# A change to a kernel

A Trainium2 kernel in raw Bass. Each change is traced through the code before it is run; then its result is given, and at the end why.

## The inputs

From the reference program:

~~~python
kernel_name = 'mk_prb_d1_jaxref_r4_2d5e0e'
~~~

The reference program's inputs, by name, type and shape:

~~~text
L0_attn_x: float32 [2, 2048, 512]
L0_attn_Wq: float32 [16, 32, 32]
L0_attn_Wdkv: float32 [16, 128, 32]
L0_attn_Wuk: float32 [16, 128, 32]
L0_attn_Wuv: float32 [16, 128, 32]
L0_attn_ln_g: float32 [16, 128]
L0_attn_ln_b: float32 [16, 128]
L0_attn_Wo_h: float32 [16, 32, 32]
L0_attn_Wo: float32 [512, 512]
L0_attn_bo: float32 [512]
L0_ffn_gate_w: float32 [512, 8]
L0_ffn_gate_b: float32 [8]
L0_ffn_expert_w: float32 [8, 512, 512]
L0_ffn_expert_b: float32 [8, 512]
~~~

## The kernel

This version passes the check below. Parts that the changes do not touch are left out, as marked.

~~~python
import numpy as np
import concourse.bass as bass
from concourse import mybir
from contextlib import ExitStack
def layer_kernel(nc, x, Wq, Wdkv, Wuk, Wuv, ln_g, ln_b, Wo_h, Wo, bo,
                 gate_w, gate_b, expert_w, expert_b, out):
    f32, f16, u32, i32 = mybir.dt.float32, mybir.dt.float16, mybir.dt.uint32, mybir.dt.int32
    ALU, ACT, AX = mybir.AluOpType, mybir.ActivationFunctionType, mybir.AxisListType.X
    ds = bass.ds
    B, S, E = x.shape
    H, L, HD = Wdkv.shape
    NE = gate_w.shape[1]
    P = 128
    KB = E // P
    HK = P // HD
    CH = 512
    CT = CH // P
    NC = S // CH
    ST = S // P
    BH = B * H
    V1 = HD + 1
    SCALE = 1.0 / float(L) ** 0.5
    WS = 256.0
    TOP = 2
    NT = B * ST
    PT = -(-(NT * TOP + NE - 1) // 2) * 2
# ... lines 27 to 31 left out
    q_dram = nc.dram_tensor("q_pieces", (2, BH * HD, S), f16, kind="Internal").ap()
    k_dram = nc.dram_tensor("k_pieces", (2, BH * HD, S), f16, kind="Internal").ap()
    v_dram = nc.dram_tensor("v_rows", (BH, P, ST, V1), f32, kind="Internal").ap()
    xn_dram = nc.dram_tensor("xn_rows", (NT * P, 2 * E), f16, kind="Internal").ap()
    id_dram = nc.dram_tensor("token_of_place", (P * PT, 1), u32, kind="Internal").ap()
    y_dram = nc.dram_tensor("expert_rows", (PT * P, E), f32, kind="Internal").ap()
    ctx = ExitStack()
    with ctx:
# ... lines 40 to 43 left out
        arena1 = sb("arena1", [P, 16384], f32)
        arena2 = sb("arena2", [P, 10304], f32)
        w_hi = sb("w_hi", [P, NE, KB * E], f16)
        w_lo = sb("w_lo", [P, NE, KB * E], f16)
        eb_bc = sb("eb_bc", [P, NE, E], f32)
        comb_hl = sb("comb_hl", [P, 2, KB, E], f16)
        bo_bc = sb("bo_bc", [P, E], f32)
        bv_bc = sb("bv_bc", [P, E], f32)
        ident = sb("ident", [P, P], f32)
        ident16 = sb("ident16", [P, P], f16)
        tri = sb("tri", [P, P], f32)
        bk = sb("bk", [P, KB], f32)
        gw_hl = sb("gw_hl", [P, KB, 2, NE], f16)
        gw_raw = sb("gw_raw", [P, KB, NE], f32)
        gb_bc = sb("gb_bc", [P, NE], f32)
# ... lines 59 to 63 left out
        chosen = sb("chosen", [P, TOP, NT, NE], f16)
        place = sb("place", [P, TOP, NT], u32)
        place_at = sb("place_at", [P, TOP, NT], u32)
# ... lines 67 to 69 left out
        token_id = sb("token_id", [P, NT], u32)
        cur = sb("cur", [P, 2 * TOP], u32)
        cur_id = sb("cur_id", [P, AHEAD_G], u32)
        ids = sb("ids", [P, PT], u32)
        x_g0 = sb("x_g0", [P, 2 * E], f16)
        def carve(arena):
            at = [0]
            def take(n, dt=f32):
                w = n if dt == f32 else n // 2
                a = arena[:, at[0]:at[0] + w]
                at[0] += w
                assert at[0] <= arena.shape[1], at[0]
# ... lines 82 to 93 stand in the diff
        bdo = t0(KB * P).rearrange("p (k c) -> p k c", k=KB)
        wo_raw = t0(4 * E).rearrange("p (n c) -> p n c", n=4)
        wo_t = t0(KB * E).rearrange("p (k c) -> p k c", k=KB)
        tA = carve(arena2)
        q_hi, q_lo, k_hi, k_lo = (tA(KB * CH, f16).rearrange("p (k s) -> p k s", k=KB) for _ in range(4))
        v_st = [tA(CT * H * V1).rearrange("p (h t f) -> p h t f", t=CT, h=H) for _ in range(2)]
        stage = [tA(E) for _ in range(2)]
        tA = carve(arena1)
        x_in = [tA(CT * E).rearrange("p (t c) -> p t c", t=CT) for _ in range(2)]
        xn = tA(CT * E).rearrange("p (t c) -> p t c", t=CT)
        x16 = tA(CT * 2 * E, f16).rearrange("p (t z c) -> p t z c", t=CT, z=2)
        xT = [tA(2 * KB * P, f16).rearrange("p (z k c) -> p z k c", z=2, k=KB) for _ in range(2)]
# ... lines 106 to 111 stand in the diff
        stats = sb("stats", [P, CT, 6], f32)
        mv = sb("mv", [P, CT, 2], f32)
        sd4 = sb("sd4", [P, CT], f32)
        rs4 = sb("rs4", [P, CT], f32)
        lg = sb("lg", [P, CT, NE], f32)
        top8 = sb("top8", [P, CT, 8], f32)
        idx8 = sb("idx8", [P, CT, 8], u32)
        idxf = sb("idxf", [P, CT, 8], f32)
        attn = arena1[:, :].rearrange("p (t g d) -> p t g d", t=ST, g=BH)
        tB = carve(arena2)
        probs = [tB(2 * CH) for _ in range(4)]
        q_st = [tB(S, f16) for _ in range(2)]
        k_st = [tB(S, f16) for _ in range(2)]
        v_sb = [tB(ST * V1).rearrange("p (j f) -> p j f", j=ST) for _ in range(2)]
# ... lines 126 to 130 left out
        half_b = sb("half_b", [P, CT, V1], f32)
        whole = sb("whole", [P, CT, V1], f32)
# ... lines 133 to 137 left out
        r_int = tR(NT * TOP).bitcast(i32)
        r_int2 = tR(NT * TOP).bitcast(i32)
        r_f = tR(NT * TOP)
        r_exp = tR(PT)
        r_ones = tR(NT)
        ones16 = tR(P, f16)
        tD = carve(arena2)
        xg_T = [tD(2 * KB * P, f16).rearrange("p (z k c) -> p z k c", z=2, k=KB) for _ in range(2)]
        y_sb = [tD(E) for _ in range(2)]
        xc = [tD(E) for _ in range(B)]
        o16 = [tD(2 * E, f16).rearrange("p (z c) -> p z c", z=2) for _ in range(B)]
        oT = [tD(2 * KB * P, f16).rearrange("p (z k c) -> p z k c", z=2, k=KB) for _ in range(B)]
        acc = [tD(E) for _ in range(B)]
        y_g = [[tD(E) for _ in range(TOP)] for _ in range(B)]
        x_g = [x_g0[:, :]] + [y_g[q // 2][q % 2].bitcast(f16) for q in range(1, AHEAD_G)]
# ... lines 153 to 159 stand in the diff
            "k_ps kh_done kl_done vv_ps v_done lg_done dve_rows dve_gates x_out0 x_out1 q_out0 q_out1 k_out0 k_out1 v_out0 v_out1 "
            "ld0 ld1 b_zero s1_ps s1_done mx_done m_ps m_done s2_ps exp_done pv_done ot_done tr_ps norm_done dveB "
            "counted cnt_ps cnt_done placed dveR id_zero id_done ids_in "
            "cur_done xg_in0 xg_in1 xg_in2 xg_in3 gt_ps gT_done z_ps half_done y_done y_st0 y_st1 "
            "xc_in0 xc_in1 o_hi_done o_lo_done otp_ps oT_done proj_ps yg_in0 yg_in1 gather_at acc_done out_done0 out_done1 dveE dve_z"
        ).split()}
        def linker(engine, semaphore, base=0):
            n = [0]
            def link(ins):
                n[0] += 1
                ins.then_inc(semaphore, 1)
                engine.wait_ge(semaphore, count(base + n[0]))
            return link, n
# ... lines 173 to 175 left out
        def count(n):
            return n + START
# ... lines 178 to 180 left out
        def wait_stored(engine):
            for h in range(2):
# ... lines 183 to 185 left out
                engine.wait_ge(s[f"v_out{h}"], count(16 * NC))
# ... lines 187 to 236 left out
            if k < S1_FROM:
                return [(0, EARLY + 2 * k), (0, EARLY + 2 * k + 1)]
            return [(1, 2 * (k - S1_FROM)), (1, 2 * (k - S1_FROM) + 1)]
        CHUNK_END = {max(n for n, pc in enumerate(PIECES) if pc[0] // CT == c): c for c in range(NC)}
        def slot_max_rows(k):
            done = slot_pieces(k - 1) if k else []
            return [(ahead, CHUNK_END[n]) for ahead, n in done if n in CHUNK_END]
        assert 2 * (NU - S1_FROM) == EARLY and (NP_ - 1) // 2 * 2 + 1 == NP_ - 1
        @block.sync
        def _(sp):
            start(sp, 0)
# ... lines 248 to 260 stand in the diff
                at = ahead_tile(i, p, 1, more)
                if at:
                    n, u, tl, ii = at
                    sp.wait_ge(s["stage_free"], count(n - 1))
                    sp.dma_start(stage[tl % 2], ew_v[:, ds(ii * B + u, 1), tl, :].rearrange("p e o -> p (e o)")
                                 ).then_inc(s[f"stage_in{tl % 2}"], 16)
                at = ahead_tile(i, p, ROWS_AHEAD - 1, more)
                if at and at[2] == CT - 1 and more:
                    n, u, tl, ii = at
                    sp.wait_ge(s["xn_done"], count(n + 1))
                    sp.dma_start(x_in[u], x_v[u][:, ds((ii + 1) * CT, CT), :]).then_inc(s[f"x_in{u}"], 16)
                at = ahead_tile(i, p, 0, more)
                if at and at[2] % 2:
                    n, u, tl, ii = at
                    h = tl // 2
                    sp.wait_ge(s["kl_done"], count(n + 1))
                    for z, a in enumerate((k_hi, k_lo)):
                        sp.dma_start(k_v[z][u][:, :, ds(ii * CH + h * 2 * P, 2 * P)],
                                     a[:, :, h * 2 * P:(h + 1) * 2 * P]).then_inc(s[f"k_out{h}"], 16)
                    if tl == CT - 1:
                        sp.wait_ge(s["v_done"], count(n + 1))
                        sp.dma_start(v_v[u][:, :, ds(ii * (CT * V1), CT * V1)],
                                     v_st[u].rearrange("p h t f -> p h (t f)")).then_inc(s[f"v_out{u}"], 16)
                at = ahead_tile(i, p, ROWS_AHEAD, more)
                if at and at[2] % 2:
                    n, u, tl, ii = at
                    h = tl // 2
                    sp.wait_ge(s["xl_done"], count(n + 1))
                    sp.dma_start(xn_v[u][:, ds(ii * CT + h * 2, 2), :],
                                 x16[:, h * 2:h * 2 + 2].rearrange("p t z c -> p t (z c)")).then_inc(s[f"x_out{h}"], 16)
                at = ahead_tile(i, p, QUERIES_AHEAD, more)
                if at and at[2] % 2:
                    n, u, tl, ii = at
                    h = tl // 2
                    sp.wait_ge(s["ql_done"], count(n + 1))
                    for z, a in enumerate((q_hi, q_lo)):
                        sp.dma_start(q_v[z][u][:, :, ds(ii * CH + h * 2 * P, 2 * P)],
                                     a[:, :, h * 2 * P:(h + 1) * 2 * P]).then_inc(s[f"q_out{h}"], 16)
            run_tiles(sp, step)
            wait_stored(sp)
            def load_head(bh, u):
                for st, dram, order in ((q_st[u], q_dram, (0, 0, 1)), (k_st[u], k_dram, (0, 1, 0))):
                    for g, z in enumerate(order):
                        sp.dma_start(st[HD * g:HD * (g + 1), :], dram[z][ds(bh * HD, HD), :]).then_inc(s[f"ld{u}"], 16)
                sp.dma_start(v_sb[u], v_dram[ds(bh, 1), :, :, :].rearrange("o r j f -> (o r) j f")).then_inc(s[f"ld{u}"], 16)
            sp.wait_ge(s["stage_free"], count(NT))
            load_head(0, 0)
            load_head(1, 1)
            with sp.Fori(0, BH // 2 - 1) as it:
                for u in range(2):
                    sp.wait_ge(s["pv_done"], count(NU * (it * 2 + u + 1)))
                    load_head(it * 2 + u + 2, u)
            with sp.Fori(0, PT // 2) as i:
                for u in range(2):
                    sp.wait_ge(s["y_done"], count(i * 2 + u + 1))
                    sp.dma_start(y_dram[ds((i * 2 + u) * P, P), :], y_sb[u]).then_inc(s[f"y_st{u}"], 16)
            def residual(i, u):
                sp.dma_start(xc[u], xc_v[u][ds(i, 1), :, :].rearrange("t p d -> (t p) d")).then_inc(s[f"xc_in{u}"], 16)
            def result(i, u):
                sp.wait_ge(s["acc_done"], count(i * B + u + 1))
                sp.dma_start(out_v[u][ds(i, 1), :, :].rearrange("t p d -> (t p) d"), acc[u]).then_inc(s[f"out_done{u}"], 16)
            for u in range(B):
                residual(0, u)
            with sp.Fori(0, ST - 1) as i:
# ... lines 325 to 329 left out
            for w in range(B):
                sp.wait_ge(s[f"out_done{w}"], count(16 * ST))
        @block.gpsimd
        def _(pool):
            g = nc.gpsimd
            start(pool, 1)
            link, _n = linker(pool, s["pool_link"])
            for t in (bdq, bdk, bdg, bdv, bdo):
                g.memset(t, 0.0)
            g.memset(ws_col[:], WS)
            g.memset(later[:], 0.0)
            g.memset(deny[:], 0.0)
            link(g.memset(eps[:], EPS))
            g.memset(ident[:], 0.0)
            g.memset(ident16[:], 0.0)
            g.memset(center, -1.0 / L)
            link(g.memset(tri[:], 0.0))
            g.sem_inc(s["zeroed"], 1)
# ... lines 348 to 350 left out
            link(g.memset(zero_ids[:], 0))
            g.affine_select(out=upper[:], in_=upper[:], compare_op=ALU.is_gt, fill=0.0, base=0,
                            pattern=[[1, P]], channel_multiplier=-1)
            for m in (ident, ident16):
                g.affine_select(out=m[:], in_=m[:], compare_op=ALU.not_equal, fill=1.0, base=0,
                                pattern=[[-1, P]], channel_multiplier=1)
            g.affine_select(out=center, in_=center, compare_op=ALU.not_equal, fill=1.0 - 1.0 / L, base=0,
# ... lines 358 to 362 left out
            g.affine_select(out=later[:], in_=later[:], compare_op=ALU.is_ge, fill=-FAR, base=0,
                            pattern=[[-P, 2], [1, 2 * P]], channel_multiplier=-1).then_inc(s["consts"], 1)
            base = _n[0]
            def step(i, p, more):
                at = ahead_tile(i, p, 0, more)
                if at:
# ... lines 369 to 372 left out
                    lnk(g.tensor_tensor(w, w, ws_col[:].to_broadcast([P, E]), ALU.mult))
                    hi = w_hi[:, ds(ii * B + u, 1), tl * E:(tl + 1) * E].rearrange("p e c -> p (e c)")
                    lo = w_lo[:, ds(ii * B + u, 1), tl * E:(tl + 1) * E].rearrange("p e c -> p (e c)")
                    lnk(g.tensor_copy(hi, w))
                    g.tensor_tensor(lo, w, hi, ALU.subtract).then_inc(s["stage_free"], 1)
                    assert cnt[0] == 2
                at = ahead_tile(i, p, QUERIES_AHEAD, more)
                if at:
# ... lines 381 to 383 left out
                    g.tensor_tensor(xr[tl % 2].rearrange("p (h d) -> p h d", h=H), xn[:, tl, :].rearrange("p (h d) -> p h d", h=H),
                                    rs[tl % 2][:].unsqueeze(2).to_broadcast([P, H, HD]), ALU.mult).then_inc(s["xr_done"], 1)
# ... lines 386 to 390 left out
            with pool.Fori(0, NT) as i:
                g.tensor_copy(cur[:, 0:TOP], place_at[:, :, ds(i, 1)].rearrange("p k o -> p (k o)"))
                g.tensor_copy(cur_id[:, 0:1], token_id[:, ds(i, 1)])
                g.drain()
                for k in range(TOP):
                    g.indirect_dma_start(out=id_dram, out_offset=bass.IndirectOffsetOnAxis(ap=cur[:, k:k + 1], axis=0),
                                         in_=cur_id[:, 0:1], in_offset=None).then_inc(s["id_done"], 16)
                pool.wait_ge(s["id_done"], (i + 1) * (16 * TOP))
            pool.wait_ge(s["id_done"], 16 * TOP * NT)
# ... lines 400 to 418 left out
            with pool.Fori(0, ST) as i:
                for u in range(B):
                    n = i * B + u
                    pool.wait_ge(s["acc_done"], count(n - 1))
                    g.tensor_copy(cur[:, TOP * u:TOP * (u + 1)],
                                  place[:, :, ds(i + u * ST, 1)].rearrange("p k o -> p (k o)")).then_inc(s["cur_done"], 1)
                    pool.wait_ge(s["cur_done"], count(PT + n + 1))
                    pool.sem_inc(s["gather_at"], 1)
                    for k in range(TOP):
                        g.indirect_dma_start(out=y_g[u][k], out_offset=None, in_=y_dram,
                                             in_offset=bass.IndirectOffsetOnAxis(ap=cur[:, TOP * u + k:TOP * u + k + 1], axis=0)
                                             ).then_inc(s[f"yg_in{u}"], 16)
        @block.scalar
        def _(act):
            a = nc.scalar
            start(act, 2)
# ... lines 435 to 447 stand in the diff
            def spread(chunk):
                act.wait_ge(s["mv_done"], count(chunk + 1))
                a.activation(sd4[:], mv[:, :, 1], ACT.Sqrt, bias=eps[:]).then_inc(s["sd4_done"], 1)
            def step(i, p, more):
                at = ahead_tile(i, p, 0, more)
                if at:
                    n, u, tl, ii = at
                    act.wait_ge(s["tr2_ps"], count(n + 1))
                    act.wait_ge(s["vv_ps"], count(n - 1))
                    a.activation(xrT[tl % 2].rearrange("p k c -> p (k c)"), PS[:, 4, :], ACT.Copy).then_inc(s["xrt_done"], 1)
                at = ahead_tile(i, p, ROWS_AHEAD, more)
                if at:
# ... lines 460 to 463 left out
                    a.activation(x16[:, tl, 0], xn[:, tl], ACT.Copy).then_inc(s["xh_done"], 1)
                at = ahead_tile(i, p, QUERIES_AHEAD, more)
                if at:
# ... lines 467 to 469 left out
                    a.activation(q_hi[:, :, tl * P:(tl + 1) * P], PS[:, 1, :].rearrange("p (k c) -> p k c", k=KB), ACT.Copy,
                                 scale=1.0 / WS).then_inc(s["qh_done"], 1)
                at = ahead_tile(i, p, TURN_AHEAD, more)
                if at:
# ... lines 474 to 476 left out
                    a.activation(xT[tl % 2].rearrange("p z k c -> p (z k c)"), PS[:, 2:4, :].rearrange("p z c -> p (z c)"),
                                 ACT.Copy).then_inc(s["xt_done"], 1)
                at = ahead_tile(i, p, QUERIES_AHEAD, more)
                if at:
                    n, u, tl, ii = at
                    act.wait_ge(s["var_done"], count(n + 1))
                    act.wait_ge(s["rs_done"], count(n - 1))
                    a.activation(sd[tl % 2][:], var[tl % 2][:], ACT.Sqrt, bias=eps[:], scale=1.0 / WS).then_inc(s["sd_done"], 1)
                at = ahead_tile(i, p, 0, more)
                if at:
                    n, u, tl, ii = at
                    act.wait_ge(s["k_ps"], count(n + 1))
                    act.wait_ge(s[f"k_out{tl // 2}"], count((ii * B + u) * 32))
                    for k in range(KB):
# ... lines 491 to 496 stand in the diff
            spread(0)
            run_tiles(act, step)
            def max_row(sh, w, c):
                act.wait_ge(s["m_ps"], count(sh * NC + c + 1))
                a.activation(q_st[w][3 * HD:3 * HD + 1, c * CH:(c + 1) * CH], PS[3 * HD:3 * HD + 1, 7, :],
                             ACT.Copy).then_inc(s["m_done"], 1)
            def heads(it, more, span):
                for kk in span:
                    if kk < 2 * NU or more:
                        c, j, (wa, wb), off, _m = UNITS[kk % NU]
                        act.wait_ge(s["s2_ps"], count(it * (2 * NU) + kk + 1))
                        act.wait_ge(s["pv_done"], count(it * (2 * NU) + kk - 3))
                        z = PS[:, 2 + 2 * (kk % 2):4 + 2 * (kk % 2), :].rearrange("p a s -> p (a s)")
                        a.activation(probs[kk % 4][:, 0:off + wb], z[:, 0:off + wb], ACT.Exp,
                                     scale=SCALE).then_inc(s["exp_done"], 1)
                        u, k = divmod(kk, NU)
# ... lines 513 to 516 left out
                    if 0 <= pk < 2 * NU and pk % NU in LAST:
# ... lines 518 to 520 left out
                        a.activation(ot[q % 2][0:2 * HD + V1, :], PS[0:2 * HD + V1, 6, :], ACT.Copy).then_inc(s["ot_done"], 1)
# ... lines 522 to 527 left out
            def turned(n, u):
                act.wait_ge(s["gt_ps"], count(n + 1))
                act.wait_ge(s["z_ps"], count(n - 1))
                a.activation(xg_T[u].rearrange("p z k c -> p (z k c)"),
                             PS[:, 4 + 2 * u:6 + 2 * u, :].rearrange("p z c -> p (z c)"), ACT.Copy).then_inc(s["gT_done"], 1)
# ... lines 533 to 535 left out
            def first_piece(i, u):
                n = i * B + u
                act.wait_ge(s["otp_ps"], count(n - 1))
                a.activation(o16[u][:, 0].rearrange("p (h d) -> p h d", h=H),
                             attn[:, ds(i, 1), u * H:(u + 1) * H, :].rearrange("p t h d -> p (t h) d"),
                             ACT.Copy).then_inc(s["o_hi_done"], 1)
            def turned_heads(n, u):
                act.wait_ge(s["otp_ps"], count(n + 1))
                act.wait_ge(s["proj_ps"], count(n - 1))
                a.activation(oT[u].rearrange("p z k c -> p (z k c)"),
                             PS[:, 4 + 2 * u:6 + 2 * u, :].rearrange("p z c -> p (z c)"), ACT.Copy).then_inc(s["oT_done"], 1)
            for u in range(B):
                first_piece(0, u)
            with act.Fori(0, ST - 1) as i:
                for u in range(B):
                    turned_heads(i * B + u, u)
                    first_piece(i + 1, u)
            for u in range(B):
                turned_heads((ST - 1) * B + u, u)
        @block.vector
        def _(dve):
# ... lines 557 to 597 stand in the diff
                for t in tiles:
                    v.bn_stats(stats[:, t, :], x_in[u][:, t, :])
                if CT - 1 not in tiles:
                    return
                v.drain()
# ... lines 603 to 608 stand in the diff
                    n, u, tl, ii = at
                    chunk = ii * B + u
                    if tl == 0:
                        lnk, cnt = linker(dve, s["dve_rows"], chunk)
                        dve.wait_ge(s["sd4_done"], count(chunk + 1))
                        lnk(v.reciprocal(rs4[:], sd4[:]))
                    dve.wait_ge(s["xr_done"], count(n - CT + 1))
                    v.tensor_scalar(xn[:, tl, :], x_in[u][:, tl, :], mv[:, tl, 0:1], rs4[:, tl:tl + 1],
                                    ALU.subtract, ALU.mult).then_inc(s["xn_done"], 1)
                at = ahead_tile(i, p, QUERIES_AHEAD, more)
                if at:
# ... lines 620 to 622 left out
                    v.tensor_tensor(prod, PS[:, 0, :], xn[:, tl, :], ALU.mult).then_inc(s["prod_done"], 1)
                at = ahead_tile(i, p, ROWS_AHEAD, more)
                if at:
                    n, u, tl, ii = at
                    dve.wait_ge(s["xh_done"], count(n + 1))
                    v.tensor_tensor(x16[:, tl, 1], xn[:, tl], x16[:, tl, 0], ALU.subtract).then_inc(s["xl_done"], 1)
                at = ahead_tile(i, p, QUERIES_AHEAD, more)
                if at:
                    n, u, tl, ii = at
                    dve.wait_ge(s["prod_done"], count(n + 1))
                    v.reduce_sum(var[tl % 2][:], prod.rearrange("p (h d) -> p h d", h=H), AX).then_inc(s["var_done"], 1)
                    dve.wait_ge(s["qh_done"], count(n + 1))
                    v.scalar_tensor_tensor(out=q_lo[:, :, tl * P:(tl + 1) * P], in0=PS[:, 1, :].rearrange("p (k c) -> p k c", k=KB),
                                           scalar=1.0 / WS, in1=q_hi[:, :, tl * P:(tl + 1) * P],
                                           op0=ALU.mult, op1=ALU.subtract).then_inc(s["ql_done"], 1)
                at = ahead_tile(i, p, 0, more)
                if at:
                    n, u, tl, ii = at
                    dve.wait_ge(s["kh_done"], count(n + 1))
                    for k in range(KB):
                        c = slice(tl * P, (tl + 1) * P)
# ... lines 644 to 653 stand in the diff
                    dve.wait_ge(s["sd_done"], count(n + 1))
                    dve.wait_ge(s["xr_done"], count(n - 1))
                    v.reciprocal(rs[tl % 2][:], sd[tl % 2][:]).then_inc(s["rs_done"], 1)
                if at and at[2] == CT - 1:
                    lnk, cnt = linker(dve, s["dve_gates"], (ii * B + u) * 2)
                    dve.wait_ge(s["g_ps"], count(n + 1))
                    G = PS[:, 7, 0:CT * 2 * NE].rearrange("p (t z e) -> p t z e", t=CT, z=2)
                    lnk(v.scalar_tensor_tensor(out=lg[:], in0=G[:, :, 0, :], scalar=1.0 / WS,
                                               in1=gb_bc[:].unsqueeze(1).to_broadcast([P, CT, NE]), op0=ALU.mult, op1=ALU.add))
                    v.scalar_tensor_tensor(out=lg[:], in0=G[:, :, 1, :], scalar=1.0 / WS, in1=lg[:],
                                           op0=ALU.mult, op1=ALU.add).then_inc(s["lg_done"], 1)
# ... lines 665 to 672 left out
                    for k in range(TOP):
                        v.tensor_tensor(chosen[:, k, ds(ii * CT + u * ST, CT), :],
                                        iota[:, 0:NE].unsqueeze(1).to_broadcast([P, CT, NE]),
                                        idxf[:, :, k:k + 1].to_broadcast([P, CT, NE]), ALU.is_equal)
# ... lines 677 to 686 left out
            v.tensor_tensor(r_m16.rearrange("p (g e) -> p g e", e=NE), chosen[:, 0], chosen[:, 1], ALU.add).then_inc(s["counted"], 1)
# ... lines 688 to 692 left out
            for e in range(NE):
                c = slice(e * NT, (e + 1) * NT)
                last = v.tensor_tensor_scan(r_incl[:, c], r_ones, r_tot[:, c], 0.0, ALU.mult, ALU.add)
            lnk(last)
            lnk(v.tensor_scalar(r_n, r_incl.rearrange(eg, e=NE)[:, :, NT - 1], float(P - 1), None, ALU.add))
# ... lines 698 to 700 left out
            lnk(v.tensor_tensor_scan(r_cum, r_ones[:, 0:NE], r_tiles, 0.0, ALU.mult, ALU.add))
            lnk(v.tensor_tensor(r_base, r_cum, r_tiles, ALU.subtract))
            lnk(v.tensor_scalar(r_base, r_base, float(P), None, ALU.mult))
            lnk(v.tensor_tensor(r_incl, r_incl, r_tot, ALU.subtract))
            lnk(v.tensor_tensor(r_incl.rearrange(eg, e=NE), r_incl.rearrange(eg, e=NE),
                                r_base.unsqueeze(2).to_broadcast([P, NE, NT]), ALU.add))
            lnk(v.tensor_tensor(r_slot.rearrange(ge, e=NE), r_in.rearrange(ge, e=NE),
                                r_incl.rearrange("p (e g) -> p g e", e=NE), ALU.add))
            for k in range(TOP):
                lnk(v.tensor_tensor(r_tmp.rearrange(ge, e=NE), chosen[:, k], r_slot.rearrange(ge, e=NE), ALU.mult))
                lnk(v.reduce_sum(r_f[:, k * NT:(k + 1) * NT], r_tmp.rearrange(ge, e=NE), AX))
# ... lines 712 to 714 left out
            lnk(v.tensor_copy(r_tmp[:, 0:NT * TOP], r_int2))
            lnk(v.tensor_scalar(r_int2, r_int, 7, None, ALU.arith_shift_right))
            lnk(v.tensor_copy(r_f, r_int2))
            v.scalar_tensor_tensor(out=place_at[:].rearrange("p k g -> p (k g)"), in0=r_tmp[:, 0:NT * TOP], scalar=float(PT),
                                   in1=r_f, op0=ALU.mult, op1=ALU.add)
            for e in range(NE):
                lnk(v.scalar_tensor_tensor(out=r_exp, in0=iota[:], scalar=r_cum[:, e:e + 1], in1=r_exp,
                                           op0=ALU.is_ge, op1=ALU.add))
# ... lines 723 to 725 left out
            for w in range(2):
                v.memset(k_st[w][3 * HD:3 * HD + 1, :].bitcast(f32), float(np.full(2, -MS, np.float16).view(np.float32)[0]))
# ... lines 728 to 730 left out
            def piece(sh, n):
                i, p, w = PIECES[n]
                c, r = divmod(i, CT)
# ... lines 734 to 736 left out
                if p < i // CT:
                    ins = v.reduce_max(pm[:, c, r, p:p + 1], PS[:, bank, 0:w], AX)
                else:
                    v.reduce_max(pm[:, c, r, p:p + 1], PS[:, bank, 0:w - P + 1], AX)
                    ins = v.tensor_tensor_reduce(out=junk[:, r, :], in0=PS[:, bank, w - P:w], in1=tri[:], scale=1.0,
                                                 scalar=LOWEST, op0=ALU.add, op1=ALU.max,
                                                 accum_out=pm[:, c, r, PMS - 1:PMS])
                ins.then_inc(s["s1_done"], 1)
                if n in CHUNK_END:
                    dve.wait_ge(s["s1_done"], count(seq + 1))
                    v.reduce_max(mx[:, c, :], pm[:, c, :, :], AX).then_inc(s["mx_done"], 1)
                    dve.wait_ge(s["mx_done"], count((sh * NC + c) * 2 + 1))
                    v.tensor_scalar(mx16[:, c, :], mx[:, c, :], 1.0 / MS, None, ALU.mult).then_inc(s["mx_done"], 1)
            def norm(it, q):
                lnk, cnt = linker(dve, s["dveB"], (it * (2 * NC) + q) * 3)
                dve.wait_ge(s["tr_ps"], count(it * (2 * NC) + q + 1))
                T = PS[:, 7, 0:CT * (2 * HD + V1)].rearrange("p (t f) -> p t f", t=CT)
                dve.wait_ge(s["norm_done"], count(it * (2 * NC) + q))
                lnk(v.tensor_copy(half_b[:], T[:, :, 2 * HD:2 * HD + V1]))
                lnk(v.tensor_tensor(whole[:], T[:, :, 0:V1], half_b[:], ALU.add))
                lnk(v.reciprocal(rden[:], whole[:, :, HD:V1]))
                u, c = divmod(q, NC)
                v.tensor_tensor(attn[:, CT * c:CT * (c + 1), ds(it * 2 + u, 1), :].rearrange("p t o d -> p t (o d)"),
                                whole[:, :, 0:HD], rden[:].to_broadcast([P, CT, HD]), ALU.mult).then_inc(s["norm_done"], 1)
            def heads(it, more, span):
                for kk in span:
                    u, k = divmod(kk, NU)
# ... lines 764 to 776 left out
            with dve.Fori(0, PT // 2) as i:
                for u in range(2):
# ... lines 779 to 782 left out
                    v.scalar_tensor_tensor(out=y_sb[u], in0=PS[:, u, :], scalar=1.0 / (WS * TOP),
                                           in1=eb_bc[:, ds(e, 1), :].rearrange("p e c -> p (e c)"),
                                           op0=ALU.mult, op1=ALU.add).then_inc(s["half_done"], 1)
                    dve.wait_ge(s["half_done"], count(n + 1))
                    v.scalar_tensor_tensor(out=y_sb[u], in0=y_sb[u], scalar=0.0, in1=bo_bc[:],
                                           op0=ALU.max, op1=ALU.add).then_inc(s["y_done"], 1)
            def second_piece(i, u):
                n = i * B + u
                dve.wait_ge(s["o_hi_done"], count(n + 1))
                v.tensor_tensor(o16[u][:, 1].rearrange("p (h d) -> p h d", h=H),
                                attn[:, ds(i, 1), u * H:(u + 1) * H, :].rearrange("p t h d -> p (t h) d"),
                                o16[u][:, 0].rearrange("p (h d) -> p h d", h=H), ALU.subtract).then_inc(s["o_lo_done"], 1)
            def sums(i, u):
# ... lines 796 to 800 left out
                lnk(v.scalar_tensor_tensor(out=acc[u], in0=PS[:, u, :], scalar=1.0 / WS, in1=xc[u], op0=ALU.mult, op1=ALU.add))
                dve.wait_ge(s[f"yg_in{u}"], (i + 1) * (16 * TOP))
                lnk(v.tensor_tensor(acc[u], acc[u], y_g[u][0], ALU.add))
                v.tensor_tensor(acc[u], acc[u], y_g[u][1], ALU.add).then_inc(s["acc_done"], 1)
            for u in range(B):
                second_piece(0, u)
            with dve.Fori(0, ST - 1) as i:
                for u in range(B):
                    second_piece(i + 1, u)
                    sums(i, u)
            for u in range(B):
                sums(ST - 1, u)
        @block.tensor
        def _(pe):
# ... lines 815 to 845 stand in the diff
            def step(i, p, more):
                at = ahead_tile(i, p, 0, more)
                if at:
                    n, u, tl, ii = at
                    pe.wait_ge(s["xr_done"], count(n + 1))
                    pe.wait_ge(s["xrt_done"], count(n))
                    for k in range(KB):
                        last = t.transpose(PS[:, 4, k * P:(k + 1) * P], xr[tl % 2][:, k * P:(k + 1) * P], ident[:])
                    last.then_inc(s["tr2_ps"], 1)
                at = ahead_tile(i, p, QUERIES_AHEAD, more)
                if at:
# ... lines 857 to 861 left out
                    for k in range(KB):
                        for q, (z, w) in enumerate(pairs):
                            last = t.matmul(PS[:, 0, k * P:(k + 1) * P], x_[:, z, k, :], bdg_hl[:, w, k, :],
# ... lines 865 to 867 left out
                    for k in range(KB):
                        for q, (z, w) in enumerate(pairs):
                            last = t.matmul(PS[:, 1, k * P:(k + 1) * P], bdq_hl[:, w, k, :], x_[:, z, k, :],
# ... lines 871 to 874 left out
                    for k in range(KB):
                        for z in range(2):
                            last = t.matmul(PS[:, 7, tl * 2 * NE:(tl + 1) * 2 * NE], x_[:, z, k, :],
                                            gw_hl[:, k].rearrange("p y e -> p (y e)"),
# ... lines 879 to 891 left out
                if at:
# ... lines 893 to 895 left out
                    for k in range(KB):
                        last = t.matmul(PS[:, 5, k * P:(k + 1) * P], bdk[:, k, :], xrT[tl % 2][:, k, :], start=True, stop=True)
                    last.then_inc(s["k_ps"], 1)
                    pe.wait_ge(s["v_done"], count(n))
                    for k in range(KB):
                        last = t.matmul(PS[:, 6, k * P:(k + 1) * P], xrT[tl % 2][:, k, :], bdv[:, k, :], start=True, stop=True)
                    last.then_inc(s["vv_ps"], 1)
# ... lines 903 to 908 left out
            def piece(sh, w, n, first):
# ... lines 910 to 912 left out
                t.matmul(PS[:, n % 2, 0:wd], q_st[w][0:3 * HD, i * P:(i + 1) * P], k_st[w][0:3 * HD, p * CH:p * CH + wd],
                         start=True, stop=True).then_inc(s["s1_ps"], 1)
            def max_row(sh, w, c, normed):
# ... lines 916 to 918 left out
                for r in range(CT):
                    last = t.matmul(PS[3 * HD:3 * HD + 1, 7, r * P:(r + 1) * P], mx16[:, c, r:r + 1], ident16[:],
                                    start=True, stop=True)
                last.then_inc(s["m_ps"], 1)
            def heads(it, more, span):
                made = 0
                rows = 0
                for kk in span:
                    u, k = divmod(kk, NU)
                    if kk < 2 * NU or more:
# ... lines 929 to 936 left out
                        for a in range(2):
                            at = a * off
                            last = t.matmul(z[:, at:at + wds[a]], k_st[u % 2][0:3 * HD + 1, (j + a) * P:(j + a + 1) * P],
                                            q_st[u % 2][0:3 * HD + 1, (c + 1) * CH - wds[a]:(c + 1) * CH],
# ... lines 941 to 955 left out
                    if 0 <= pk and (pk < 2 * NU or more):
                        pu, p_ = divmod(pk, NU)
# ... lines 958 to 961 left out
                        for a in range(2):
                            rows_ = slice(2 * HD * a, 2 * HD * a + V1)
# ... lines 964 to 976 left out
                    if tk >= 0 and tk % NU in LAST:
# ... lines 978 to 981 left out
                        for r in range(CT):
                            W_ = 2 * HD + V1
                            last = t.transpose(PS[:, 7, r * W_:(r + 1) * W_], ot[q % 2][0:W_, r * P:(r + 1) * P], ident[0:W_, 0:W_])
# ... lines 985 to 997 left out
            def turn(n, i, q):
# ... lines 999 to 1001 left out
                for z in range(2):
                    for k in range(KB):
                        last = t.matmul(PS[:, 4 + 2 * u + z, k * P:(k + 1) * P], x_g[q][:, z * E + k * P:z * E + (k + 1) * P],
# ... lines 1005 to 1007 left out
            def experts(i, more):
                for q in range(AHEAD_G):
# ... lines 1010 to 1016 left out
                    for q_, (k, z, y) in enumerate(terms):
                        w = (w_hi, w_lo)[y]
                        last = t.matmul(PS[:, u, :], xg_T[u][:, z, k, :],
                                        w[:, ds(e, 1), k * E:(k + 1) * E].rearrange("p e c -> p (e c)"),
# ... lines 1021 to 1036 left out
            def outs(i, more):
                for u in range(B):
# ... lines 1039 to 1044 left out
                    for q_, (k, z, y) in enumerate(terms):
                        last = t.matmul(PS[:, u, :], oT[u][:, z, k, :], comb_hl[:, y, k, :],
# ... lines 1047 to 1052 left out
_INS = ["x", "Wq", "Wdkv", "Wuk", "Wuv", "ln_g", "ln_b", "Wo_h", "Wo", "bo", "gate_w", "gate_b", "expert_w", "expert_b"]
# ... lines 1054 to 1071 left out
~~~

## The check

Each version is built for the chip and then run in the instruction-level simulator with its race detector on. The run must end, and the outputs must be finite and agree with the reference within bounds. A version can fail by a data race, a semaphore race, a deadlock, NaN or inf, wrong values, a read of memory that it has not written, or a refusal by the build. The simulator fills memory that was never written with NaN and refuses most reads of bytes that still belong to an earlier tile.

## Change 1, to the kernel above

~~~diff
--- before.py
+++ after.py
@@ -82,12 +82,16 @@
                 return a if dt == f32 else a.bitcast(dt)
             return take
         t0 = carve(arena1)
+        t0(2 * CT * E)
         wdkv = t0(H * HD)
         wuk = t0(H * HD)
         wuv = t0(H * HD)
         wc = t0(H * HD)
         gwuk = t0(H * HD)
         gwuv = t0(H * HD)
+        bwuv = t0(H * HD)
+        ones = t0(P)
+        bo_c = t0(KB)
         g_t = t0(H)
         b_t = t0(H)
         center = t0(P)
@@ -106,6 +110,7 @@
         xr = [tA(E) for _ in range(2)]
         xrT = [tA(KB * P).rearrange("p (k c) -> p k c", k=KB) for _ in range(2)]
         prod = tA(E)
+        tA(E + 2 * P + 64)
         bdq_hl, bdg_hl = (tA(2 * KB * P, f16).rearrange("p (z k c) -> p z k c", z=2, k=KB) for _ in range(2))
         bdq, bdk, bdg, bdv = (tA(KB * P).rearrange("p (k c) -> p k c", k=KB) for _ in range(4))
         var, sd, rs = ([sb(f"{name}{u}", [P, H], f32) for u in range(2)] for name in ("var", "sd", "rs"))
@@ -153,7 +158,7 @@
         junk = bv_bc[:, :].rearrange("p (r c) -> p r c", r=CT)
         PS = ctx.enter_context(nc.psum_tensor("PS", [P, 8, CH], f32))
         s = {n: sem(n) for n in (
-            "w_in wqo_in g_in zeroed consts wc_ps wc_done gw_done fold_ps fold_done bk_ps bk_done bv_ps bv_done "
+            "w_in wqo_in g_in wo_in gate_in bias_in boc_done bob_ps bob_done zeroed consts wc_ps wc_done gw_done fold_ps fold_done bk_ps bk_done bv_ps bv_done "
             "wot_ps wot_done comb_ps comb_hi comb_done gates_done dve0 "
             "bd_done x_in0 x_in1 stage_in0 stage_in1 stage_free pool_link mv_done sd4_done xn_done xh_done xl_done tp_ps "
             "xt_done y_ps q_ps g_ps prod_done var_done sd_done rs_done xr_done tr2_ps xrt_done qh_done ql_done "
@@ -248,13 +253,11 @@
             sp.dma_start(wdkv.rearrange("p (h d) -> p h d", h=H), Wdkv.rearrange("h l d -> l h d")).then_inc(s["w_in"], 16)
             sp.dma_start(wuk.rearrange("p (h d) -> p h d", h=H), Wuk.rearrange("h l d -> l h d")).then_inc(s["w_in"], 16)
             sp.dma_start(wuv.rearrange("p (h d) -> p h d", h=H), Wuv.rearrange("h l d -> l h d")).then_inc(s["w_in"], 16)
-            sp.dma_start(wo_raw, Wo.rearrange("(n p) c -> p n c", p=P)).then_inc(s["w_in"], 16)
             sp.wait_ge(s["zeroed"], count(1))
             for j in range(HK):
                 r = slice(HD * j, HD * (j + 1))
                 sp.dma_start(bdq[r, :, r], Wq.rearrange("(k j) i o -> j i k o", j=HK)[j]).then_inc(s["wqo_in"], 16)
                 sp.dma_start(bdo[r, :, r], Wo_h.rearrange("(k j) e d -> j e k d", j=HK)[j]).then_inc(s["wqo_in"], 16)
-            sp.wait_ge(s["comb_done"], count(KB))
             for u in range(B):
                 sp.dma_start(x_in[u], x_v[u][:, 0:CT, :]).then_inc(s[f"x_in{u}"], 16)
             def step(i, p, more):
@@ -435,13 +438,14 @@
             with nc.allow_non_contiguous_dma(reason="small per-head vectors, once"):
                 act.dma_start(g_t, ln_g.rearrange("h l -> l h")).then_inc(s["g_in"], 16)
                 act.dma_start(b_t, ln_b.rearrange("h l -> l h")).then_inc(s["g_in"], 16)
-            act.dma_start(gw_raw[:], gate_w.rearrange("(k p) e -> p k e", p=P)).then_inc(s["g_in"], 16)
-            act.dma_start(gb_bc[:], gate_b.partition_broadcast(P)).then_inc(s["g_in"], 16)
-            act.dma_start(bo_bc[:], bo.partition_broadcast(P)).then_inc(s["g_in"], 16)
-            act.dma_start(eb_bc[:], expert_b.partition_broadcast(P)).then_inc(s["g_in"], 16)
+            act.dma_start(wo_raw, Wo.rearrange("(n p) c -> p n c", p=P)).then_inc(s["wo_in"], 16)
+            act.dma_start(gw_raw[:], gate_w.rearrange("(k p) e -> p k e", p=P)).then_inc(s["gate_in"], 16)
+            act.dma_start(gb_bc[:], gate_b.partition_broadcast(P)).then_inc(s["gate_in"], 16)
+            act.dma_start(bo_bc[:], bo.partition_broadcast(P)).then_inc(s["bias_in"], 16)
+            act.dma_start(eb_bc[:], expert_b.partition_broadcast(P)).then_inc(s["bias_in"], 16)
             for k in range(KB):
                 act.wait_ge(s["wot_ps"], count(k + 1))
-                a.activation(wo_t[:, k, :], PS[:, k, :], ACT.Copy).then_inc(s["wot_done"], 1)
+                a.activation(wo_t[:, k, :], PS[:, 6 + k % 2, :], ACT.Copy).then_inc(s["wot_done"], 1)
             for k in range(KB):
                 act.wait_ge(s["comb_ps"], count(k + 1))
                 a.activation(comb_hl[:, 0, k, :], PS[:, 4 + k, :], ACT.Copy, scale=WS).then_inc(s["comb_hi"], 1)
@@ -491,6 +495,10 @@
                         last = a.activation(k_hi[:, k, tl * P:(tl + 1) * P], PS[:, 5, k * P:(k + 1) * P], ACT.Identity,
                                             bias=bk[:, k:k + 1])
                     last.then_inc(s["kh_done"], 1)
+                    act.wait_ge(s["vv_ps"], count(n + 1))
+                    act.wait_ge(s[f"v_out{u}"], count(ii * 16))
+                    a.activation(v_st[u][:, :, tl, 0:HD], PS[:, 6, :].rearrange("p (h d) -> p h d", h=H),
+                                 ACT.Copy).then_inc(s["v_done"], 1)
                 at = ahead_tile(i, p, ROWS_AHEAD + 1, more)
                 if at and at[2] == 0:
                     spread(at[3] * B + at[1])
@@ -557,41 +565,6 @@
             v = nc.vector
             start(dve, 3)
             link, n0 = linker(dve, s["dve0"])
-            dve.wait_ge(s["g_in"], count(96))
-            dve.wait_ge(s["w_in"], count(64))
-            def per_head(t):
-                return t.rearrange("p (h d) -> p h d", h=H)
-            for w, r in ((wuk, gwuk), (wuv, gwuv)):
-                last = v.tensor_tensor(per_head(r), per_head(w), g_t.unsqueeze(2).to_broadcast([P, H, HD]), ALU.mult)
-            last.then_inc(s["gw_done"], 1)
-            link(v.tensor_scalar(gw_raw[:], gw_raw[:], WS, None, ALU.mult))
-            link(v.tensor_copy(gw_hl[:, :, 0], gw_raw[:]))
-            v.tensor_tensor(gw_hl[:, :, 1], gw_raw[:], gw_hl[:, :, 0], ALU.subtract).then_inc(s["gates_done"], 1)
-            dve.wait_ge(s["wc_ps"], count(1))
-            v.tensor_copy(wc, PS[:, 0, :]).then_inc(s["wc_done"], 1)
-            dve.wait_ge(s["fold_ps"], count(1))
-            for b, bd, scale in ((1, bdk, 1.0), (2, bdg, WS / L), (3, bdv, 1.0)):
-                for j in range(HK):
-                    r = slice(HD * j, HD * (j + 1))
-                    v.tensor_scalar(bd[r, :, r], PS[r, b, 0:P].rearrange("p (k c) -> p k c", k=KB), scale, None, ALU.mult)
-            v.tensor_copy(bk[:], PS[:, 4, 0:KB])
-            v.tensor_copy(bv_bc[:], PS[:, 5, :]).then_inc(s["fold_done"], 1)
-            v.tensor_scalar(bo_bc[:], bo_bc[:], 1.0 / TOP, None, ALU.mult)
-            v.tensor_scalar(eb_bc[:], eb_bc[:], 1.0 / TOP, None, ALU.mult)
-            dve.wait_ge(s["wqo_in"], count(16 * 2 * HK))
-            link(v.tensor_scalar(bdq, bdq, WS, None, ALU.mult))
-            v.tensor_copy(bdg_hl[:, 0], bdg)
-            link(v.tensor_copy(bdq_hl[:, 0], bdq))
-            v.tensor_tensor(bdg_hl[:, 1], bdg, bdg_hl[:, 0], ALU.subtract)
-            v.tensor_tensor(bdq_hl[:, 1], bdq, bdq_hl[:, 0], ALU.subtract).then_inc(s["bd_done"], 1)
-            for k in range(KB):
-                dve.wait_ge(s["comb_hi"], count(k + 1))
-                v.scalar_tensor_tensor(out=comb_hl[:, 1, k, :], in0=PS[:, 4 + k, :], scalar=WS, in1=comb_hl[:, 0, k, :],
-                                       op0=ALU.mult, op1=ALU.subtract).then_inc(s["comb_done"], 1)
-            dve.wait_ge(s["consts"], count(1))
-            for u in range(2):
-                last = v.memset(v_st[u][:, :, :, HD:V1], 1.0)
-            link(last)
             def means(u, ii, tiles):
                 if 0 in tiles:
                     dve.wait_ge(s[f"x_in{u}"], count((ii + 1) * 16))
@@ -603,6 +576,52 @@
                 for t in range(CT):
                     last = v.bn_aggr(mv[:, t, :], stats[:, t, :])
                 last.then_inc(s["mv_done"], 1)
+            dve.wait_ge(s["g_in"], count(32))
+            dve.wait_ge(s["w_in"], count(48))
+            def per_head(t):
+                return t.rearrange("p (h d) -> p h d", h=H)
+            v.memset(ones, 1.0)
+            for w, vec, r in ((wuk, g_t, gwuk), (wuv, g_t, gwuv), (wuv, b_t, bwuv)):
+                last = v.tensor_tensor(per_head(r), per_head(w), vec.unsqueeze(2).to_broadcast([P, H, HD]), ALU.mult)
+            last.then_inc(s["gw_done"], 1)
+            dve.wait_ge(s["wc_ps"], count(1))
+            v.tensor_copy(wc, PS[:, 0, :]).then_inc(s["wc_done"], 1)
+            dve.wait_ge(s["gate_in"], count(32))
+            link(v.tensor_scalar(gw_raw[:], gw_raw[:], WS, None, ALU.mult))
+            link(v.tensor_copy(gw_hl[:, :, 0], gw_raw[:]))
+            v.tensor_tensor(gw_hl[:, :, 1], gw_raw[:], gw_hl[:, :, 0], ALU.subtract).then_inc(s["gates_done"], 1)
+            dve.wait_ge(s["fold_ps"], count(1))
+            for b, bd, scale in ((2, bdg, WS / L), (1, bdk, 1.0), (3, bdv, 1.0)):
+                for j in range(HK):
+                    r = slice(HD * j, HD * (j + 1))
+                    v.tensor_scalar(bd[r, :, r], PS[r, b, :].rearrange("p (k c) -> p k c", k=KB)[:, :, r], scale, None, ALU.mult)
+            for j in range(HK):
+                r = slice(HD * j, HD * (j + 1))
+                v.tensor_copy(bk[r, :], PS[r, 4, 0:H].rearrange("p (k j) -> p k j", k=KB)[:, :, j])
+            v.tensor_copy(bv_bc[:], PS[:, 5, :]).then_inc(s["fold_done"], 1)
+            dve.wait_ge(s["wqo_in"], count(16 * 2 * HK))
+            dve.wait_ge(s["fold_done"], count(1))
+            link(v.tensor_tensor(prod, bdo.rearrange("p k c -> p (k c)"), bv_bc[:], ALU.mult))
+            v.reduce_sum(bo_c, prod.rearrange("p (k c) -> p k c", k=KB), AX).then_inc(s["boc_done"], 1)
+            link(v.tensor_scalar(bdq, bdq, WS, None, ALU.mult))
+            v.tensor_copy(bdg_hl[:, 0], bdg)
+            link(v.tensor_copy(bdq_hl[:, 0], bdq))
+            v.tensor_tensor(bdg_hl[:, 1], bdg, bdg_hl[:, 0], ALU.subtract)
+            v.tensor_tensor(bdq_hl[:, 1], bdq, bdq_hl[:, 0], ALU.subtract).then_inc(s["bd_done"], 1)
+            dve.wait_ge(s["bias_in"], count(32))
+            v.tensor_scalar(eb_bc[:], eb_bc[:], 1.0 / TOP, None, ALU.mult)
+            link(v.tensor_scalar(bo_bc[:], bo_bc[:], 1.0 / TOP, None, ALU.mult))
+            dve.wait_ge(s["bob_ps"], count(1))
+            v.scalar_tensor_tensor(out=bo_bc[:], in0=PS[:, 2, :], scalar=1.0 / TOP, in1=bo_bc[:],
+                                   op0=ALU.mult, op1=ALU.add).then_inc(s["bob_done"], 1)
+            for k in range(KB):
+                dve.wait_ge(s["comb_hi"], count(k + 1))
+                v.scalar_tensor_tensor(out=comb_hl[:, 1, k, :], in0=PS[:, 4 + k, :], scalar=WS, in1=comb_hl[:, 0, k, :],
+                                       op0=ALU.mult, op1=ALU.subtract).then_inc(s["comb_done"], 1)
+            dve.wait_ge(s["consts"], count(1))
+            for u in range(2):
+                last = v.memset(v_st[u][:, :, :, HD:V1], 1.0)
+            link(last)
             def step(i, p, more):
                 at = ahead_tile(i, p, ROWS_AHEAD, more)
                 if at:
@@ -644,10 +663,6 @@
                         last = v.scalar_tensor_tensor(out=k_lo[:, k, c], in0=PS[:, 5, k * P:(k + 1) * P], scalar=bk[:, k:k + 1],
                                                       in1=k_hi[:, k, c], op0=ALU.add, op1=ALU.subtract)
                     last.then_inc(s["kl_done"], 1)
-                    dve.wait_ge(s["vv_ps"], count(n + 1))
-                    dve.wait_ge(s[f"v_out{u}"], count(ii * 16))
-                    v.tensor_tensor(v_st[u][:, :, tl, 0:HD], PS[:, 6, :].rearrange("p (h d) -> p h d", h=H),
-                                    bv_bc[:].rearrange("p (h d) -> p h d", h=H), ALU.add).then_inc(s["v_done"], 1)
                 at = ahead_tile(i, p, QUERIES_AHEAD, more)
                 if at:
                     n, u, tl, ii = at
@@ -815,31 +830,36 @@
             t = nc.tensor
             start(pe, 4)
             pe.wait_ge(s["consts"], count(1))
-            pe.wait_ge(s["w_in"], count(64))
+            pe.wait_ge(s["w_in"], count(48))
             t.matmul(PS[:, 0, :], center, wdkv, start=True, stop=True).then_inc(s["wc_ps"], 1)
-            pe.wait_ge(s["g_in"], count(96))
+            pe.wait_ge(s["gw_done"], count(1))
+            t.matmul(PS[:, 5, :], ones, bwuv, start=True, stop=True)
+            for k in range(KB):
+                c = slice(P * k, P * (k + 1))
+                t.matmul(PS[:, 4, HK * k:HK * (k + 1)], wuk[:, c], b_t[:, HK * k:HK * (k + 1)], start=True, stop=True)
             pe.wait_ge(s["wc_done"], count(1))
-            pe.wait_ge(s["gw_done"], count(1))
-            for h in range(H):
-                k, j = divmod(h, HK)
-                o = slice(HD * j, HD * (j + 1))
-                c = slice(HD * h, HD * (h + 1))
-                f = slice(HD * k, HD * (k + 1))
-                t.matmul(PS[o, 1, f], wc[:, c], gwuk[:, c], start=True, stop=True)
-                t.matmul(PS[o, 2, f], wc[:, c], wc[:, c], start=True, stop=True)
-                t.matmul(PS[o, 3, f], wc[:, c], gwuv[:, c], start=True, stop=True)
-                t.matmul(PS[o, 4, k:k + 1], wuk[:, c], b_t[:, h:h + 1], start=True, stop=True)
-                last = t.matmul(PS[:, 5, c], b_t[:, h:h + 1].to_broadcast([P, P]), wuv[:, c], start=True, stop=True)
+            for k in range(KB):
+                c = slice(P * k, P * (k + 1))
+                t.matmul(PS[:, 2, c], wc[:, c], wc[:, c], start=True, stop=True)
+                t.matmul(PS[:, 1, c], wc[:, c], gwuk[:, c], start=True, stop=True)
+                last = t.matmul(PS[:, 3, c], wc[:, c], gwuv[:, c], start=True, stop=True)
             last.then_inc(s["fold_ps"], 1)
-            pe.wait_ge(s["fold_done"], count(1))
+            pe.wait_ge(s["wo_in"], count(16))
             for k in range(KB):
                 for n in range(4):
-                    last = t.transpose(PS[:, k, n * P:(n + 1) * P], wo_raw[:, n, k * P:(k + 1) * P], ident[:])
+                    last = t.transpose(PS[:, 6 + k % 2, n * P:(n + 1) * P], wo_raw[:, n, k * P:(k + 1) * P], ident[:])
                 last.then_inc(s["wot_ps"], 1)
+                if k % 2:
+                    pe.wait_ge(s["wot_done"], count(k + 1))
+            pe.wait_ge(s["fold_done"], count(1))
             pe.wait_ge(s["wqo_in"], count(16 * 2 * HK))
             for k in range(KB):
-                pe.wait_ge(s["wot_done"], count(k + 1))
                 t.matmul(PS[:, 4 + k, :], bdo[:, k, :], wo_t[:, k, :], start=True, stop=True).then_inc(s["comb_ps"], 1)
+            pe.wait_ge(s["boc_done"], count(1))
+            for k in range(KB):
+                last = t.matmul(PS[:, 2, :], bo_c[:, k:k + 1].to_broadcast([P, P]), wo_t[:, k, :], start=k == 0, stop=k == KB - 1)
+            last.then_inc(s["bob_ps"], 1)
+            pe.wait_ge(s["bob_done"], count(1))
             pe.wait_ge(s["comb_done"], count(KB))
             pe.wait_ge(s["gates_done"], count(1))
             pe.wait_ge(s["bd_done"], count(1))
~~~

### Trace

**Step 1. Hunks in order.**
- Carve of `arena1` for setup (`t0`): a skip of `2 * CT * E`; new `bwuv`, `ones`, `bo_c`.
- Carve of `arena1` for the projection phase (`tA`): a skip of `E + 2 * P + 64` after `prod`.
- Semaphores: new `wo_in gate_in bias_in boc_done bob_ps bob_done`.
- SP: the `wo_raw` load and the `comb_done` wait before the `x_in` loads are gone.
- ACT: loads the `wo_raw` data and splits the `g_in` counts; `wo_t` copies now read banks 6 and 7; ACT now writes `v_st` from bank 6.
- DVE: setup reordered; the folds read 128x128 blocks; new `prod`, `bo_c`, `bo_bc` work; the `v_st` write is removed.
- PE: wide folds in banks 1 to 5, transposes in banks 6 and 7, a new `bo_c` matmul group in bank 2.

**Step 2. Sizes.** One bank `PS[:, 1, :]` of 512 columns is viewed as KB blocks of P, so KB=4 and E=512. Partition `3 * HD` serves as a row start, which with HD=32 is 96; HK=4, H=16, CT=4, B=2. `attn` fills 16384 words with ST=16.

**Step 3. Setup carve in words.** The skip covers 0..4096. `wdkv, wuk, wuv, wc, gwuk, gwuv, bwuv` take 7*512, up to 7680. `ones` ends at 7808, `bo_c` at 7812, `g_t` and `b_t` at 7844, `center` at 7972, `bdo` at 8484, `wo_raw` (2048) at 10532, `wo_t` (2048) at 12580. Within `wo_t`, row k=0 is 10532..11044, k=1 is 11044..11556, k=2 is 11556..12068, k=3 is 12068..12580.

**Step 4. Projection carve.** `x_in` 0..4096, `xn` to 6144, `x16` (4096 f16, so 2048 words) to 8192, `xT` to 9216, `xr` to 10240, `xrT` to 11264, `prod` 11264..11776, skip of 832 to 12608, `bdq_hl, bdg_hl` to 13632, `bdq..bdv` to 15680. This is below 16384, so the assert holds. Persistent weights start at 12608, past 12580. That boundary is clean.

**Step 5. Are early `x_in` loads safe without the `comb_done` wait?** They write 0..4096, and no setup tile lives there since the skip. SP's removed wait protected only those bytes. Safe.

**Step 6. Wide folds.** `t.matmul(PS[:, 1, c], wc[:, c], gwuk[:, c]...)` gives 128x128; head j's block sits at rows r, columns r of block k. DVE reads `PS[r, b, :]...[:, :, r]`, shape [32, 4, 32], matching `bd[r, :, r]`. For `bk`, column 4k+j of bank 4 at rows r of j holds `wuk` of head 4k+j times its `b_t`; the `[:, :, j]` view picks it. Bank 5 is `ones` transposed times `bwuv`, the column sum of b*wuv in every partition. PE waits `gw_done` before it, and `ones` and `bwuv` precede that increment on DVE. `b_t` and `wuk` came in under `g_in` 32 and `w_in` 48. The values agree with the old ones.

**Step 7. Banks in setup.** Transposes: k=0 bank 6, k=1 bank 7, then `wot_done` 2; k=2 bank 6, k=3 bank 7, then `wot_done` 4. ACT reads bank 6 for k=0 while PE writes bank 7, and DVE reads banks 1 to 5 meanwhile: different banks. Comb matmuls write banks 4..7 after `fold_done` and `wot_done` 4. The bias group uses bank 2, which DVE left before `fold_done`. No bank conflict arises.

**Step 8. The new use of `prod`.** DVE runs `link(v.tensor_tensor(prod, bdo..., bv_bc[:], ALU.mult))` during setup. Previously `prod` was written only in tiles, after PE had waited `comb_done`. Its bytes are 11264..11776. Does any live setup tile hold them? By step 3, `wo_t` does: words 11264..11556 are the tail of k=1, words 11556..11776 the head of k=2.

ACT writes those in `a.activation(wo_t[:, k, :], PS[:, 6 + k % 2, :], ACT.Copy)`, k=1 and 2. What orders the two engines? DVE before the write waits `wc_ps`, `gate_in`, `fold_ps`, `wqo_in`, and its own `fold_done`. None of these comes after a `wo_t` copy. ACT before its copy waits only `wot_ps` 2 and 3. PE raises those after `wo_in` 16 and `wot_done` 2, and it waits `fold_done` only after the whole transpose loop. The `fold_done` edge, moreover, does not cover the later `prod` write. So the DVE write and the ACT write of the same words have no path between them either way.

**Step 9. Readers of those words.** PE reads `wo_t[:, 1, :]` and `wo_t[:, 2, :]` in the comb matmuls after `fold_done`, `wqo_in` and `wot_done`. DVE may be writing `prod` at that time, as both were released by `fold_done` and `wqo_in`. `boc_done` is waited only after all comb matmuls. That is a second unordered pair. If `prod` lands after the copies, the bias matmul reads products in place of Wo; if before, `v.reduce_sum(bo_c, prod...)` may read Wo values. Either way values may also go wrong, but the unordered access comes first.

**Step 10. Bias algebra.** `bo_c[e, k]` sums Wo_h[e, d]*bv[d], and the group over k multiplies with `wo_t`. Scaling by 1/TOP and two experts restores one. Softmax weights sum to one, so moving the value bias out of `v_st` is sound. `bo_bc` is linked before the final add.

**Step 11. `v_st` on ACT.** ACT waits `vv_ps` n+1 and `v_out{u}`; PE waits `v_done` n before bank 6 is reused. DVE's memset of column HD:V1 touches other elements. SP's store needs that memset to be ordered: it waits `kl_done` n+1, a DVE increment after the memset. This closes.

**Step 12. Waiting cycles.** DVE waits `bob_ps`; PE needs `boc_done`, raised earlier on DVE, and `wot_done`, raised by ACT behind DVE's earlier `gw_done` and `wc_done`. `comb_hi` comes from ACT on `comb_ps`, before `bob_ps`. PE then waits `bob_done` and `comb_done`. No cycle shows.

**Step 13. Weighing.** The layout arithmetic puts `prod` inside `wo_t`, and no semaphore connects DVE's write with ACT's writes or PE's comb reads. A race detector should find it on any schedule, ahead of wrong values at the end. The forecast is a data race in SBUF on words 11264..11776 of `arena1`.

Verdict before the run: it fails with a data race (chance of passing: 4 in 100).

### Result

The version failed with a data race.

~~~text
RaceCondition: Single-core race (core 0)
WRITE(arena1) without proper synchronization with prior op WRITE(arena1) which is Activation instruction #9, but this WRITE is only synchronized with Activation instructions through #0.
Prior Instruction I-1130 : ACT Activation wait:S[wot_ps]>=6 out=[dt.float32@arena1_set+11044:[[16384, 128], [1, 512]]] in=[dt.float32@PS_set+3584:[[4096, 128], [1, 512]], 0, 1, 0] func=ActivationFunctionType.Copy  update:S[wot_done]++1
Current Instruction I-2235 : DVE TensorTensor wait:S[fold_done]>=5 out=[dt.float32@arena1_set+11264:[[16384, 128], [1, 512]]] in=[dt.float32@arena1_set+7972:[[16384, 128], [1, 512]], dt.float32@bv_bc_set:[[512, 128], [1, 512]]] op=AluOpType.mult  update:S[dve0]++1
~~~

## Trying a fix

Step 8 found it: I-1130 is ACT's `wo_t` copy for k=1 at 11044..11556, I-2235 DVE's `prod` write at 11264. Step 9's PE reads share the cure: `prod` must start past `wo_t`'s end, 12580, so the skip belongs before it, enlarged to 1344 words.

~~~diff
--- before.py
+++ after.py
@@ -110,6 +110,6 @@
         xr = [tA(E) for _ in range(2)]
         xrT = [tA(KB * P).rearrange("p (k c) -> p k c", k=KB) for _ in range(2)]
+        tA(2 * E + 2 * P + 64)
         prod = tA(E)
-        tA(E + 2 * P + 64)
         bdq_hl, bdg_hl = (tA(2 * KB * P, f16).rearrange("p (z k c) -> p z k c", z=2, k=KB) for _ in range(2))
         bdq, bdk, bdg, bdv = (tA(KB * P).rearrange("p (k c) -> p k c", k=KB) for _ in range(4))
~~~

With the skip first, `prod` takes 12608..13120, past every setup tile. The pieces `bdq_hl, bdg_hl` end at 14144 and `bdq` to `bdv` at 16192, below 16384, so the carve still fits and no wait or count changes. The remaining risk is a second fault hidden by the first, in the bias group on bank 2 or in ACT's `v_st` write; their printed waits appear to close, so a pass is likely. Chance of passing: 86 in 100.

The patched version passed the check.

The run confirms that moving `prod` clears the reported race, and no second fault showed; the patched version was not run on a chip. It cures the fault: `prod` now shares no word with a setup tile, and no wait is added. It gives up 512 words, leaving 192 of 16384 free. `bwuv`, last read before `fold_ps`, could have held the setup product instead.

## Why change 1 failed

The deciding rule, from the Trainium skill's "Trainium Architecture — The Big Picture", is that engines run in parallel and are ordered only through semaphores. Before the change the addresses protected these lines: without the skip and the new tiles, `wo_t` ended at word 7840, well below `prod`. The first `prod` write also stood in `step`, behind DVE's waits on `comb_hi`. A chip could be harmed, depending on timing, by corrupted `wo_t` or `bo_c`; not run.

The trace in hindsight. Step 8 decided it, on the layouts of steps 3 and 4; the message confirms both, with `bdo` at 7972 as well.

One false detail is in step 8: "PE raises those after `wo_in` 16 and `wot_done` 2". PE raises `wot_ps` 2 before it waits for `wot_done` 2; of the two, `wot_ps` 3 alone comes after that wait. The race is unaffected.

The second pair, in step 9, is unordered by the code but the message does not name it; the patched version removes the overlap behind it. The patched version keeps the changes closed in steps 5, 6, 7, 10, 11 and 12, so its pass supports them in the simulator. Step 4's addresses from `prod` onward move up, and the carve still fits.

To carry over. When a setup computation borrows a scratch tile from a later carve of the same arena, work out its word range against every setup tile in that arena. Either keep it clear of all of them, or make sure that its accesses are ordered against their writes and reads, in a direction that keeps each value until its last use.
